# A change to a kernel

A Trainium2 kernel in raw Bass. Each change is traced through the code before it is run; then its result is given, and at the end why.

## The inputs

From the reference program:

~~~python
kernel_name = 'mk_flamingo_gated_d2_seqx_r8_6ca507'
~~~

The reference program's inputs, by name, type and shape:

~~~text
x: float32 [16, 128, 256]
ctx_2048: float32 [16, 128, 256]
mask_BxSx4224_bf0: bool [16, 128, 528]
g_xattn: float32 [2]
g_ffn: float32 [2]
L0_xattn_encoding: float32 [2, 1, 1, 256, 8]
L0_xattn_Wq: float32 [128, 128]
L0_xattn_bq: float32 [128]
L0_xattn_Wk: float32 [128, 128]
L0_xattn_bk: float32 [128]
L0_xattn_Wv: float32 [128, 128]
L0_xattn_bv: float32 [128]
L0_xattn_Wm: float32 [128, 128]
L0_xattn_bm: float32 [128]
L0_ffn_w1: float32 [1024, 256]
L0_ffn_w2: float32 [256, 1024]
L1_xattn_wq: float32 [256, 256]
L1_xattn_wk: float32 [256, 256]
L1_xattn_wv: float32 [256, 256]
L1_xattn_wo: float32 [256, 256]
L1_ffn_gate_w: float32 [8, 256]
L1_ffn_w_gate: float32 [8, 256, 176]
L1_ffn_w_up: float32 [8, 256, 176]
L1_ffn_w_down: float32 [8, 176, 256]
L1_ffn_sw_gate: float32 [256, 704]
L1_ffn_sw_up: float32 [256, 704]
L1_ffn_sw_down: float32 [704, 256]
L1_ffn_shared_gate_w: float32 [256, 1]
~~~

## The kernel

This version passes the check below. Parts that the changes do not touch are left out, as marked.

~~~python
from contextlib import ExitStack
import numpy as np
import concourse.bass as bass
from concourse import mybir
F32 = mybir.dt.float32
BF16 = mybir.dt.bfloat16
F16 = mybir.dt.float16
ALU = mybir.AluOpType
ACT = mybir.ActivationFunctionType
AX = mybir.AxisListType
P = 128
B = 16
D = 256
H, HD = 16, 8
INNER = 1024
E, I, IS = 8, 176, 704
HID = E * I + IS
NCH = -(-HID // P)
NCO = E + 1
GROUP = 4
NG = B // GROUP
EPS = 1e-5
# ... lines 23 to 29 stand in the diff
        self.rep = 2 * half + odd if rep is None else rep
    def plus(self, k):
        n = self.odd + k
        return At(self.half + n // 2, n % 2, self.rep + k)
    @property
    def b(self):
        return self.half * 2 + self.odd
    def count(self, per, more):
        return self.half * (2 * per) + (self.odd * per + more)
    def real(self):
        return 0 <= self.rep < B
def steps(eng, body, first, last, lead, tail, cut=None, between=None):
    for n in range(first, lead):
        body(At(n // 2, n % 2))
    marks = [lead] + [cut] * (cut is not None) + [B - tail]
    for k in range(len(marks) - 1):
        if k:
            between()
        with eng.Fori(marks[k] // 2, marks[k + 1] // 2) as half:
            body(At(half, 0, marks[k]))
            body(At(half, 1, marks[k] + 1))
    for n in range(B - tail, last):
        body(At(n // 2, n % 2))
def build(nc, a, out):
    ctx = ExitStack()
    with ctx:
        def sb(name, shape, dt=F32):
            return ctx.enter_context(nc.sbuf_tensor(name, shape, dt))
        def sem(name):
            return ctx.enter_context(nc.semaphore(name))
# ... lines 60 to 74 left out
        qst = first([2, H, D], BF16)
        kst = first([2, H, D], BF16)
        pT = first([8, 2 * D])
        vst = first([2, 2, H, 32])
        o_sb = first([4, D])
        first.at = 0
        wgu = first([2, 2 * HID])
        first.at = 0
        wd_hi = first([NCH, D], F16)
        wd_lo = first([NCH, D], F16)
        first.at = 2 * 2 * HID
        wd = first([NCH, D])
        wC = first([4, 2, D])
        second = Arena("second_arena", 2 * 2 * HID)
        w1 = second([2, INNER])
        w2 = second([8, D])
        second.at = 0
        wgu_hi = second([2, 2 * HID], F16)
        wgu_lo = second([2, 2 * HID], F16)
        third = Arena("third_arena", 9856)
        w1q = third([2, INNER], BF16)
        w2q = third([8, D], BF16)
        h1 = third([INNER])
        h2 = third([2, INNER])
        hr = third([2, INNER])
        hT = third([2, 8, P], BF16)
        third.at = 0
# ... lines 102 to 109 left out
        third.at = 0
# ... lines 111 to 116 left out
        third.at = 9 * 512
# ... lines 118 to 128 left out
        on = fourth([D])
        fourth.at = 0
# ... lines 131 to 133 left out
        xdT = fourth([2, 2, P])
        x_all = sb("x_all", [P, B, D])
        stat = sb("stat", [P, B, 2])
        bnst = sb("bnst", [P, 2, 6])
        agg = sb("agg", [P, 2])
        rstd = sb("rstd", [P, B])
        half_pow = sb("half_pow", [P, 2 * B])
        ident = sb("ident", [P, P])
        identb = sb("identb", [P, P], BF16)
        gates = sb("gates", [P, 4])
        tg = sb("tg", [P, 4])
# ... lines 145 to 148 left out
        smallA = sb("smallA", [P, 8])
        wA = sb("wA", [P, 6, P])
        rot = sb("rot", [P, 2, D])
# ... lines 152 to 154 left out
        nmT = sb("nmT", [16, 2, D], BF16)
        wsum = sb("wsum", [P, 2])
        onesf = sb("onesf", [P, P])
        wmean = sb("wmean", [P, 2])
        wscale = sb("wscale", [P, 2])
        tb = sb("tb", [P, 8, B])
# ... lines 161 to 164 left out
        dqw = sb("dqw", [P, 1])
# ... lines 166 to 170 left out
        wr = sb("wr", [P, 2, NCO])
        wmp = sb("wmp", [P, 2, 8])
# ... lines 173 to 183 stand in the diff
        s_wB = sem("ffn_weights_loaded")
        s_wC = sem("attention_weights_loaded")
        s_wD = sem("expert_weights_loaded")
        s_wS = sem("sel_loaded")
        s_b0 = sem("prepared_b")
        s_b1 = sem("prepared_b_scalar")
# ... lines 190 to 202 left out
        s_yB = sem("ffn_output_done")
# ... lines 204 to 210 stand in the diff
        s_xcTs = sem("xc_turned_stored")
# ... lines 212 to 231 left out
        s_xdTs = sem("xdT_stored")
        s_xr = sem("x_scaled")
        s_vb = sem("vector_step_b")
        s_ur = sem("vector_step_routing")
# ... lines 236 to 241 stand in the diff
        s_whi = sem("weights_high_parts")
        s_wlo = sem("weights_low_parts")
# ... lines 244 to 249 left out
        s_lg = sem("logits_done")
# ... lines 251 to 263 left out
        s_cst = sem("constants_loaded")
        s_ctx = [sem("ctx_loaded_even"), sem("ctx_loaded_odd")]
        s_prep = sem("prepared_by_vector")
        s_pool0 = sem("prepared_by_gpsimd")
        s_act0 = sem("prepared_by_scalar")
        s_bm = sem("bias_product_done")
        s_dve = sem("vector_step")
# ... lines 271 to 289 left out
        s_mx = [[sem(f"max_rows_loaded_{u}_{hf}") for hf in range(2)] for u in range(2)]
# ... lines 291 to 299 left out
        s_apart = {e: sem(f"apart_{n}") for n, e in enumerate(
# ... lines 301 to 303 left out
        s_xA = sem("x_updated_a")
        s_st_r = sem("stats_ready_a")
# ... lines 306 to 312 stand in the diff
        k_scr = [nc.dram_tensor(f"k_scratch_{u}", (2, NPART * HD, 8 * D), BF16).ap() for u in range(2)]
# ... lines 314 to 321 left out
        psYB = bank[6]
        psTx, psTp, psQK, psV, psO, psSc, psYC = bank[0:7]
        psTd = bank[7]
        psWm = bank[7]
        psG, psU, psC, acc = bank[4:6], bank[6:8], bank[0:2], pair[1][:, :]
        GU_PIECE, DN_PIECE = 2 * 2 * HID // 8, NCH * D // 8
# ... lines 328 to 338 left out
        class Chain:
            def __init__(self, eng, s):
                self.eng, self.s, self.n, self.base = eng, s, 0, 0
            def __call__(self, ins):
                ins.then_inc(self.s, 1)
                self.n += 1
                return ins
            def wait(self):
                self.eng.wait_ge(self.s, self.base + self.n)
        def apart(eng):
# ... lines 349 to 371 stand in the diff
                for hf in range(2):
                    sp.dma_start(scr[at.odd][hf].rearrange("(a d) (h n) -> (d h) a n", a=NPART, n=D),
                                 parts[64 * hf:64 * hf + 64, at.odd, w, :, :])\
                      .then_inc(written[at.odd], 16)
            def load_stack(at, hf):
                if at.rep >= 2:
                    sp.wait_ge(s_st, at.count(16, -32 + 8 * hf + 8))
# ... lines 379 to 383 left out
                sp.dma_start(kst[0:STACK, at.odd, heads, :],
                             k_scr[at.odd][hf].unsqueeze(0).to_broadcast([NPART, n, 8 * D]))\
                  .then_inc(s_stk[at.odd][hf], 16)
                for a_ in range(NPART):
                    sp.dma_start(qst[n * a_:n * a_ + n, at.odd, heads, :],
                                 q_scr[at.odd][hf, HD * a_:HD * a_ + HD].unsqueeze(0)
# ... lines 390 to 396 stand in the diff
                apart(sp)
# ... lines 398 to 408 left out
            def step(at):
                last, nxt, two, three = at.plus(-1), at.plus(1), at.plus(2), at.plus(3)
                if nxt.real():
                    load_stack(nxt, 1)
                if two.real():
                    write_parts(two, 0)
                if at.real():
                    load_max(at, 1)
                if last.real():
                    write_o(last)
                if two.real():
                    write_parts(two, 1)
                if last.real():
                    compact(last)
                if two.real():
                    load_stack(two, 0)
                if three.real():
# ... lines 426 to 434 stand in the diff
            sp.wait_ge(s_xA, B)
            sp.dma_start(wC[:, :, :, :], a["wC"]).then_inc(s_wC, 16)
# ... lines 437 to 443 stand in the diff
                if at.rep >= 2:
# ... lines 445 to 452 left out
            for g in range(NG):
                sp.wait_ge(s_yD, g + 1)
                sp.dma_start(out[GROUP * g:GROUP * g + GROUP].rearrange("b s d -> s b d"),
                             x_all[:, GROUP * g:GROUP * g + GROUP, :]).then_inc(s_out, 16)
            sp.wait_ge(s_out, 16 * NG)
# ... lines 458 to 473 stand in the diff
                    pool.wait_ge(written[at.odd], at.half * 32)
# ... lines 475 to 485 left out
                nc.gpsimd.tensor_tensor(parts[:, at.odd, w, 2, :], r, parts[:, at.odd, w, 1, :],
                                        ALU.subtract).then_inc(ready, 1)
            def divide(at):
                pool.wait_ge(s_rd, at.count(1, 1))
                if at.rep >= 1:
# ... lines 491 to 496 stand in the diff
                if at.plus(-2).real():
                    divide(at.plus(-2))
                if at.plus(3).real():
# ... lines 500 to 523 stand in the diff
                pool.wait_ge(s_vd, at.count(1, 1))
                if at.rep >= 2:
                    pool.wait_ge(s_xd, at.count(1, -1))
                nc.gpsimd.tensor_tensor(rstdd[:, at.odd:at.odd + 1], vard[:, at.odd:at.odd + 1],
                                        half_pow[:, 0:1], ALU.pow).then_inc(s_rsd, 1)
            steps(pool, rstd_d, 0, B, 2, 2)
        @block.scalar
# ... lines 531 to 536 stand in the diff
                    act.wait_ge(s_pv, at.count(4, h // 4 - 1))
                nc.scalar.activation(pT[:, h % 8, :], psST[h % 2][:, :], ACT.Exp,
                                     scale=float(HD) ** -0.5).then_inc(s_exp, 1)
# ... lines 540 to 546 left out
            def store_max(at, hf):
                act.wait_ge(s_mt, at.count(2, hf + 1))
                if at.rep >= 1:
                    last = at.plus(-1)
                    act.wait_ge(s_mx[last.odd][hf], last.half * 16 + 16)
                nc.scalar.activation(nmT[:, hf, :], psMb[0:16, 0:D], ACT.Copy).then_inc(s_me, 1)
            def store_v(at):
                act.wait_ge(s_v, at.count(1, 1))
                if at.rep == 0:
                    act.wait_ge(s_pool0, 5)
# ... lines 557 to 563 left out
            def step(at):
                nxt, last = at.plus(1), at.plus(-1)
                for slot in range(8):
                    if at.real():
                        exp(at, 2 * slot)
                        exp(at, 2 * slot + 1)
                    if slot == 0 and last.real():
                        store_o(last, 1)
                    if slot == 1 and at.real():
                        store_max(at, 1)
                    if slot == 3 and nxt.real():
                        store_v(nxt)
                    if slot == 4 and at.real():
                        store_o(at, 0)
                    if slot == 5 and nxt.real():
                        store_max(nxt, 0)
# ... lines 580 to 592 stand in the diff
                if at.rep >= 2:
# ... lines 594 to 597 left out
            def gelu(at):
# ... lines 599 to 601 left out
                nc.scalar.activation(h1[:, :], psH[at.odd], ACT.Gelu,
                                     scale=tb[:, 6, bass.ds(at.b, 1)]).then_inc(s_g1, 1)
            def gelu_again(at):
# ... lines 605 to 607 left out
                elif at.rep == 0:
                    act.wait_ge(s_b1, 2)
                nc.scalar.activation(h2[:, at.odd, :], h1[:, :], ACT.Gelu).then_inc(s_g2, 1)
            def squares(at):
                act.wait_ge(s_g2, at.count(1, 1))
                nc.scalar.activation(h1[:, :], h2[:, at.odd, :], ACT.Square,
                                     accum_out=ssq[:, at.odd:at.odd + 1]).then_inc(s_sq, 1)
# ... lines 615 to 636 left out
            def high_part(n, at, src, dst, size, scale):
                cols = bass.ds(at.count(size, -n * size), size)
                nc.scalar.activation(flat(dst)[:, cols], flat(src)[:, cols], ACT.Copy,
                                     scale=scale).then_inc(s_whi, 1)
            def act_c(at):
                nxt, two, old, older = at.plus(1), at.plus(2), at.plus(-2), at.plus(-3)
                if older.real():
                    act.wait_ge(s_lg, older.count(1, 1))
                    nc.scalar.activation(lg[:, bass.ds(older.b, 1), :].rearrange("p b e -> p (b e)"),
                                         psTd[:, D:D + NCO], ACT.Copy).then_inc(s_lgs, 1)
# ... lines 647 to 659 left out
                if two.real():
                    act.wait_ge(s_xcT, two.count(1, 1))
                    if two.rep >= 2:
                        act.wait_ge(s_vC, two.count(1, -1))
# ... lines 664 to 669 stand in the diff
                        act.wait_ge(s_yC, at.count(1, 0))
# ... lines 671 to 673 left out
                if nxt.real():
# ... lines 675 to 677 left out
                    nc.scalar.activation(pc[:, nxt.odd, :], psSc[:, 0:D], ACT.Exp,
                                         bias=smc[:, nxt.odd, 0:1], scale=float(D) ** -0.5,
                                         accum_out=smc[:, nxt.odd, 1:2]).then_inc(s_eC, 1)
                if old.real():
                    act.wait_ge(s_xdT, old.count(1, 1))
                    turned = psTd[:, 0:D].rearrange("p (c s) -> p c s", c=2)
                    nc.scalar.activation(xT_hi[:, :, bass.ds(old.b * P, P)], turned, ACT.Copy)
                    if old.rep >= 2:
                        act.wait_ge(s_xlo, old.count(1, -1))
# ... lines 687 to 698 stand in the diff
            act.wait_ge(s_rt, 1)
            nc.scalar.activation(rk[:, 0, :, :], rk[:, 0, :, :], ACT.Exp).then_inc(s_rta, 1)
            nc.scalar.activation(cf[:, :, E], lg[:, :, E], ACT.Exp, scale=-1.0).then_inc(s_rta, 1)
            def silu(g, c):
# ... lines 703 to 705 left out
                nc.scalar.activation(gs[0:n, slot(c), :], psG[slot(c)][0:n, :], ACT.Silu,
                                     scale=wsc[0:n, 0:1]).then_inc(s_si, 1)
# ... lines 708 to 727 left out
            high_hidden(NG - 1, NCH - 1)
# ... lines 729 to 738 stand in the diff
                    ins = nc.tensor.matmul(psM[:, w * D:w * D + D], wA[:, w, :], xn[:, at.odd, :],
# ... lines 740 to 753 left out
            def scores(at, n):
                hf, c, hg = n // 4, (n // 2) % 2, n % 2
                if n in (0, 4):
                    pe.wait_ge(s_stk[at.odd][hf], at.half * 64 + 64)
                if at.rep > 0 or n >= 2:
                    pe.wait_ge(s_max, at.count(8, n - 1))
# ... lines 760 to 767 stand in the diff
                for c in range(2):
                    ins = nc.tensor.transpose(psMb[0:16, c * P:c * P + P],
                                              npart[:, hf, c, :, :].rearrange("p a h -> p (a h)"),
                                              identb[:, :])
                ins.then_inc(s_mt, 1)
            def shifted(at, h):
                if h in (0, 8):
                    pe.wait_ge(s_mx[at.odd][h // 8], at.half * 16 + 16)
                if at.rep > 0 or h >= 2:
# ... lines 777 to 784 stand in the diff
                if g == 0:
# ... lines 786 to 802 left out
            def step(at):
                last, nxt, two, three = at.plus(-1), at.plus(1), at.plus(2), at.plus(3)
                old = at.plus(-2)
                for slot in range(8):
# ... lines 807 to 831 left out
                    if slot == 4:
                        if old.real():
# ... lines 834 to 837 left out
                            else:
                                pe.wait_ge(s_xA, at.count(1, -2))
# ... lines 840 to 842 left out
                    if slot == 5 and nxt.real():
                        if old.real():
                            pe.wait_ge(s_xA, old.count(1, 1))
# ... lines 846 to 854 left out
            project_q(At(0, 0))
            pe.wait_ge(s_qu, 1)
# ... lines 857 to 868 stand in the diff
                if at.rep >= 1:
# ... lines 870 to 901 left out
            def step_b(at):
                last, old, two = at.plus(-1), at.plus(-2), at.plus(2)
                if two.real():
                    turn_x(two)
                if old.real():
                    output(old)
                if last.real():
                    turn_h(last)
                if two.real():
                    hidden(two)
            step_b(At(-1, 0))
            step_b(At(-1, 1))
            steps(pe, step_b, 0, B + 2, 4, 4)
            pe.wait_ge(s_xB, B)
            pe.wait_ge(s_wC, 32)
# ... lines 917 to 928 stand in the diff
                        pe.wait_ge(s_qkCs, nxt.count(1, 0))
# ... lines 930 to 937 left out
                if last.real():
# ... lines 939 to 941 left out
                    for e in range(2):
# ... lines 943 to 948 stand in the diff
# ... lines 949 to 1062 left out
            pe.wait_ge(s_wlo, 8)
# ... lines 1064 to 1069 left out
            down(NG - 1, NCH - 2)
# ... lines 1071 to 1089 stand in the diff
            nc.vector.tensor_copy(identb[:, :], ident[:, :])
            nc.vector.tensor_scalar(wA[:, 5, :], wA[:, 5, :], tg[:, 0:1], None, ALU.mult)\
              .then_inc(s_prep, 1)
# ... lines 1093 to 1100 stand in the diff
                nc.vector.tensor_scalar(xn[:, at.odd, :], x_all[:, bass.ds(at.b, 1), :].rearrange("p b d -> p (b d)"),
                                        stat[:, bass.ds(at.b, 1), 0], rstd[:, bass.ds(at.b, 1)],
                                        ALU.subtract, ALU.mult).then_inc(s_xn, 1)
# ... lines 1104 to 1112 left out
            def maximum(at, n):
                hf, c, hg = n // 4, (n // 2) % 2, n % 2
# ... lines 1115 to 1121 left out
            def split_max(at, hf):
                dve.wait_ge(s_max, at.count(8, 4 * hf + 4))
# ... lines 1124 to 1140 left out
            def statistics(at):
# ... lines 1142 to 1152 left out
                nc.vector.tensor_scalar(stat[:, bass.ds(at.b, 1), :].rearrange("p b d -> p (b d)"),
                                        agg[:, :], 0.0, None, ALU.add).then_inc(s_st_r, 1)
            def step(at):
                old, nxt, two, three = at.plus(-2), at.plus(1), at.plus(2), at.plus(3)
                for slot in range(8):
                    if slot == 0 and at.real():
                        split_max(at, 1)
                    if nxt.real():
                        maximum(nxt, slot)
                    if slot == 0 and two.real():
                        rotate(two, 1, s_k, s_ku, s_kp)
                    if slot == 1 and old.real():
                        invert(old)
                    if slot == 4:
                        if nxt.real():
                            split_max(nxt, 0)
                        if old.real():
                            update(old)
                    if slot == 5:
                        if three.real():
                            normalise(three)
                        if old.real():
                            statistics(old)
                    if slot == 6 and three.real():
                        rotate(three, 0, s_q, s_qu, s_qp)
# ... lines 1178 to 1207 stand in the diff
            v.wait()
            v(tt(tb[:, 5, :], tb[:, 2, :], tb[:, 4, :], ALU.mult))
            v(tt(tb[:, 0, :], tb[:, 4, :], rstd[:, :], ALU.mult))
            v.wait()
# ... lines 1212 to 1238 stand in the diff
                if at.rep >= 1:
                    dve.wait_ge(s_xi, at.count(1, 0))
                ts(xr[:, :], xb(at), stat[:, bass.ds(at.b, 1), 0], tb[:, 7, bass.ds(at.b, 1)],
                   ALU.subtract, ALU.mult).then_inc(s_xr, 1)
# ... lines 1243 to 1248 left out
            def update_b(at):
                dve.wait_ge(s_yB, at.count(1, 1))
                nc.vector.scalar_tensor_tensor(xb(at), psYB[:, 0:D], tq[:, at.odd, 7:8], xb(at),
                                               ALU.mult, ALU.add).then_inc(s_xB, 1)
# ... lines 1253 to 1266 left out
            def step_b(at):
# ... lines 1268 to 1302 left out
                if here:
                    dve.wait_ge(s_tq, at.count(6, 5))
# ... lines 1305 to 1310 stand in the diff
                                    ALU.mult, ALU.mult))
                if here:
# ... lines 1313 to 1315 left out
                    ts(hr[:, at.odd, :], h2[:, at.odd, :], col(6), ROUND, ALU.mult, ALU.add)\
                        .then_inc(s_hi, 1)
            step_b(At(-2, 1))
# ... lines 1319 to 1328 stand in the diff
                   rstd[:, bass.ds(at.b, 1)], ALU.subtract, ALU.mult).then_inc(s_xc, 1)
            def step_c(at):
                last, nxt, three = at.plus(-1), at.plus(1), at.plus(3)
                old, older = at.plus(-2), at.plus(-3)
# ... lines 1333 to 1341 left out
                if last.real():
                    dve.wait_ge(s_yC, last.count(1, 1))
                    dve.wait_ge(s_rC, last.count(1, 1))
                    nc.vector.scalar_tensor_tensor(xb(last), psYC[:, 0:D], smc[:, last.odd, 3:4],
                                                   xb(last), ALU.mult, ALU.add).then_inc(s_xC, 1)
# ... lines 1347 to 1404 left out
            def largest_weights():
# ... lines 1406 to 1419 left out
                ts(wsc[:, 5:6], wsc[:, 6:7], wsc[:, 1:2], None, ALU.mult).then_inc(s_d0, 1)
            def normal_d(at):
# ... lines 1422 to 1424 left out
                ts(xd[:, at.odd, :], xb(at), stat[:, bass.ds(at.b, 1), 0],
                   rstdd[:, at.odd:at.odd + 1], ALU.subtract, ALU.mult).then_inc(s_xd, 1)
# ... lines 1427 to 1434 left out
            u.wait()
            wide = lambda t: t.unsqueeze(2).to_broadcast([P, B, E])
            tt(rk[:, 0, :, :], l8, wide(den[:, :]), ALU.subtract).then_inc(s_rt, 1)
            dve.wait_ge(s_rta, 2)
            other = rk[:, 0, :, :].unsqueeze(2).to_broadcast([P, B, E, E])
# ... lines 1440 to 1451 stand in the diff
            u(nc.vector.tensor_reduce(rk[:, 1, :, :], cm[0], AX.X, ALU.add))
            u.wait()
            u(ts(rk[:, 1, :, :], rk[:, 1, :, :], 2.0, None, ALU.is_lt))
            u.wait()
            u(tt(rk[:, 2, :, :], rk[:, 0, :, :], rk[:, 1, :, :], ALU.mult))
            u.wait()
            u(nc.vector.tensor_reduce(den[:, :], rk[:, 2, :, :], AX.X, ALU.add))
            u.wait()
            u(nc.vector.reciprocal(den[:, :], den[:, :]))
            u.wait()
            u(tt(cf[:, :, 0:E], rk[:, 2, :, :], wide(den[:, :]), ALU.mult))
            u(ts(cf[:, :, E], cf[:, :, E], 1.0, None, ALU.add))
            u.wait()
            u(nc.vector.reciprocal(cf[:, :, E], cf[:, :, E]))
            u.wait()
            u(ts(cf[:, :, :], cf[:, :, :], tg[:, 3:4], None, ALU.mult))
            u.wait()
            u(nc.vector.tensor_copy(cfp[:, :, 0, :], cf[:, :, :]))
            u.wait()
            u(tt(cfr[:, :, :], cf[:, :, :], cfp[:, :, 0, :], ALU.subtract))
            u.wait()
            u(nc.vector.tensor_copy(cfp[:, :, 1, :], cfr[:, :, :]))
            u.wait()
# ... lines 1475 to 1509 left out
def host_arrays(i):
# ... lines 1511 to 1515 left out
    wq, wk, wv, wm = (f(f"L0_xattn_{n}") for n in ("Wq", "Wk", "Wv", "Wm"))
# ... lines 1517 to 1524 left out
    wgu = np.concatenate([flat(f("L1_ffn_w_gate")), f("L1_ffn_sw_gate"),
                          flat(f("L1_ffn_w_up")), f("L1_ffn_sw_up")], 1)
    wd = np.zeros((NCH * P, D), np.float32)
    wd[:HID] = np.concatenate([f("L1_ffn_w_down").reshape(E * I, D), f("L1_ffn_sw_down")], 0)
# ... lines 1529 to 1535 stand in the diff
        "ctxT": f("ctx_2048").transpose(0, 2, 1),
        "wgu": chunks(wgu), "wd": chunks(wd),
        "wr": chunks(np.concatenate([f("L1_ffn_gate_w").T, f("L1_ffn_shared_gate_w")], 1)),
        "sel": sel, "tri": tri,
# ... lines 1540 to 1556 left out
~~~

## The check

Each version is built for the chip and then run in the instruction-level simulator with its race detector on. The run must end, and the outputs must be finite and agree with the reference within bounds. A version can fail by a data race, a semaphore race, a deadlock, NaN or inf, wrong values, a read of memory that it has not written, or a refusal by the build. The simulator fills memory that was never written with NaN and refuses most reads of bytes that still belong to an earlier tile.

## Change 1, to the kernel above

~~~diff
--- before.py
+++ after.py
@@ -23,7 +23,7 @@
 ROUND = 1.5 * 2.0 ** 23
 NPART = 3
 STACK = NPART * NPART * HD
-MAXROW = 96
+ONES = float(np.array([0x3F803F80], np.uint32).view(np.float32)[0])
 class At:
     def __init__(self, half, odd, rep=None):
         self.half, self.odd = half, odd
@@ -173,11 +173,11 @@
         wmax = sb("wmax", [P, 2])
         wmaxr = sb("wmaxr", [1, 2])
         wsc = sb("wsc", [P, 8])
-        vard = sb("vard", [P, 2])
+        vard = sb("vard", [P, 4])
         rstdd = sb("rstdd", [P, 2])
         lg = sb("lg", [P, B, NCO])
         rk = sb("rk", [P, 4, B, E])
-        tri = sb("tri", [P, 2, E * E])
+        tri = sb("tri", [P, E * E])
         cf = sb("cf", [P, B, NCO])
         cfr = sb("cfr", [P, B, NCO])
         cfp = sb("cfp", [P, B, 3, NCO], BF16)
@@ -204,7 +204,6 @@
         s_xB = sem("x_updated_b")
         s_bnB = sem("bn_stats_done_b")
         s_stB = sem("stats_ready_b")
-        s_c0 = sem("prepared_c")
         s_kv = [sem("ctx_keys_loaded_even"), sem("ctx_keys_loaded_odd")]
         s_xc = sem("xc_ready")
         s_xcT = sem("xc_turned")
@@ -236,6 +235,8 @@
         s_ws = sem("weights_summed")
         s_c1 = sem("max_found_c")
         s_r0 = sem("sum_inverted_step")
+        s_vB = sem("variance_ready_b")
+        s_rsB = sem("rstd_ready_b")
         s_vd = sem("variance_ready_d")
         s_rsd = sem("rstd_ready_d")
         s_wmp = sem("weight_maxima_of_pieces")
@@ -306,7 +307,7 @@
         s_out = sem("stored")
         block = ctx.enter_context(nc.Block())
         CONST_DMAS = 6
-        PB_RSTD, PB_NORM, PB_DONE = 1, 2, 3
+        PB_DONE = 3
         PD_COMBINED, PD_ROW, PD_SCALES = 1, 2, 6
         RT_DONE = 2
         q_scr = [nc.dram_tensor(f"q_scratch_{u}", (2, NPART * HD, 8 * D), BF16).ap() for u in range(2)]
@@ -349,23 +350,27 @@
             eng.sem_inc(s_apart[eng.engine], 1)
         @block.sync
         def _(sp):
-            for g in range(4):
+            def load_x(g):
                 sp.dma_start(x_all[:, 4 * g:4 * g + 4, :],
                              a["x"][4 * g:4 * g + 4].rearrange("b s d -> s b d")).then_inc(s_x[g], 16)
-            sp.dma_start(wA[:, :, :], a["wA"]).then_inc(s_cst, 16)
-            sp.dma_start(rot[:, :, :], a["rot"]).then_inc(s_cst, 16)
-            sp.dma_start(smallA[:, :], a["smallA"]).then_inc(s_cst, 16)
-            sp.dma_start(ident[:, :], a["ident"]).then_inc(s_cst, 16)
-            sp.dma_start(gates[:, 0:2], a["g_xattn"].partition_broadcast(P)).then_inc(s_cst, 16)
-            sp.dma_start(gates[:, 2:4], a["g_ffn"].partition_broadcast(P)).then_inc(s_cst, 16)
-            sp.dma_start(w1, a["w1"]).then_inc(s_wB, 16)
-            sp.dma_start(w2, a["w2"]).then_inc(s_wB, 16)
             def load_ctx(at):
                 if at.rep >= 2:
                     sp.wait_ge(s_v, at.count(1, -1))
                     apart(sp)
                 sp.dma_start(ctx_in[:, at.odd, :], a["ctx"][bass.ds(at.b, 1)]
                              .rearrange("b s d -> (b s) d")).then_inc(s_ctx[at.odd], 16)
+            load_x(0)
+            sp.dma_start(smallA[:, :], a["smallA"]).then_inc(s_cst, 16)
+            sp.dma_start(wA[:, :, :], a["wA"]).then_inc(s_cst, 16)
+            sp.dma_start(rot[:, :, :], a["rot"]).then_inc(s_cst, 16)
+            sp.dma_start(ident[:, :], a["ident"]).then_inc(s_cst, 16)
+            sp.dma_start(gates[:, 0:2], a["g_xattn"].partition_broadcast(P)).then_inc(s_cst, 16)
+            sp.dma_start(gates[:, 2:4], a["g_ffn"].partition_broadcast(P)).then_inc(s_cst, 16)
+            load_ctx(At(0, 0))
+            for g in range(1, 4):
+                load_x(g)
+            sp.dma_start(w1, a["w1"]).then_inc(s_wB, 16)
+            sp.dma_start(w2, a["w2"]).then_inc(s_wB, 16)
             def write_parts(at, w):
                 scr, ready, written = ((q_scr, s_qp, s_qw), (k_scr, s_kp, s_kw))[w]
                 sp.wait_ge(ready, at.count(1, 1))
@@ -390,7 +395,7 @@
                                  .to_broadcast([NPART, HD, 8 * D])).then_inc(s_stk[at.odd][hf], 16)
             def load_max(at, hf):
                 sp.wait_ge(s_me, at.count(2, hf + 1))
-                sp.dma_start(qst[MAXROW:MAXROW + 2, at.odd, 8 * hf:8 * hf + 8, :], nmT[:, hf, :])\
+                sp.dma_start(qst[STACK:STACK + 2, at.odd, 8 * hf:8 * hf + 8, :], nmT[:, hf, :])\
                   .then_inc(s_mx[at.odd][hf], 16)
             def write_o(at):
                 sp.wait_ge(s_oe, at.count(2, 2))
@@ -426,9 +431,7 @@
                     load_ctx(three)
                 if nxt.real():
                     load_max(nxt, 0)
-            load_ctx(At(0, 0))
-            sp.wait_ge(s_prep, 1)
-            sp.wait_ge(s_pool0, 6)
+            sp.wait_ge(s_pool0, 1)
             step(At(-1, 0))
             step(At(-1, 1))
             steps(sp, step, 0, B + 1, 4, 4)
@@ -437,7 +440,7 @@
             sp.dma_start(wr[:, :, :], a["wr"]).then_inc(s_wC, 16)
             sp.dma_start(wgu[:, :, :], a["wgu"]).then_inc(s_wD, 16)
             sp.dma_start(wd[:, :, :], a["wd"]).then_inc(s_wD, 16)
-            sp.dma_start(tri[:, :, :], a["tri"].partition_broadcast(P)).then_inc(s_wD, 16)
+            sp.dma_start(tri[:, :], a["tri"].partition_broadcast(P)).then_inc(s_wD, 16)
             sp.wait_ge(s_xB, B)
             sp.dma_start(self_, a["sel"]).then_inc(s_wS, 16)
             def load_keys(at):
@@ -458,16 +461,20 @@
         @block.gpsimd
         def _(pool):
             ch = Chain(pool, s_pool0)
+            ch(nc.gpsimd.memset(kst[64:96, :, :, :].bitcast(F32), ONES))
+            ch.wait()
             ch(nc.gpsimd.memset(half_pow[:, 0:B], -0.5))
             ch(nc.gpsimd.memset(half_pow[:, B:2 * B], 0.5))
             nc.gpsimd.memset(onesf[:, :], 1.0)
-            ch(nc.gpsimd.memset(vst[:, :, :, :, 0:8], 0.0))
             ch(nc.gpsimd.memset(vst[:, :, :, :, 8:16], 1.0))
             ch(nc.gpsimd.memset(vst[:, :, :, :, 16:32], 0.0))
-            ch(nc.gpsimd.memset(qst[:, :, :, :].bitcast(F32), 0.0))
             ch.wait()
-            pool.wait_ge(s_prep, 2)
-            ch(nc.gpsimd.tensor_tensor(rstd[:, :], rstd[:, :], half_pow[:, 0:B], ALU.pow))
+            def power_of_variance(batches, after):
+                pool.wait_ge(s_prep, after)
+                n = batches.stop - batches.start
+                nc.gpsimd.tensor_tensor(rstd[:, batches], rstd[:, batches], half_pow[:, 0:n],
+                                        ALU.pow).then_inc(s_pool0, 1)
+            power_of_variance(slice(0, 4), 1)
             def split(at, w, used, ready, written):
                 pool.wait_ge(used, at.count(1, 1))
                 if at.rep >= 2:
@@ -491,6 +498,13 @@
                     pool.wait_ge(s_wm, at.count(1, 0))
                 nc.gpsimd.tensor_tensor(on[:, :], oc[:, 0, :], rden, ALU.mult)\
                   .then_inc(s_on, 1)
+            def norms(batches, after):
+                pool.wait_ge(s_b0, after)
+                n = batches.stop - batches.start
+                nc.gpsimd.tensor_tensor(rstd[:, batches], rstd[:, batches], half_pow[:, 0:n],
+                                        ALU.pow)
+                nc.gpsimd.tensor_tensor(tb[:, 3, batches], tb[:, 3, batches],
+                                        half_pow[:, B:B + n], ALU.pow).then_inc(s_pool0, 1)
             def step(at):
                 if at.plus(2).real():
                     split(at.plus(2), 1, s_ku, s_kp, s_kw)
@@ -500,24 +514,29 @@
                     split(at.plus(3), 0, s_qu, s_qp, s_qw)
             split(At(0, 0), 0, s_qu, s_qp, s_qw)
             step(At(-1, 0))
+            power_of_variance(slice(4, B), 4)
             step(At(-1, 1))
-            steps(pool, step, 0, B + 2, 4, 4)
-            pool.wait_ge(s_b0, PB_RSTD)
-            nc.gpsimd.tensor_tensor(rstd[:, :], rstd[:, :], half_pow[:, 0:B], ALU.pow)\
-              .then_inc(s_pool0, 1)
-            pool.wait_ge(s_b0, PB_NORM)
-            nc.gpsimd.tensor_tensor(tb[:, 3, :], tb[:, 3, :], half_pow[:, B:2 * B], ALU.pow)\
-              .then_inc(s_pool0, 1)
+            steps(pool, step, 0, B + 1, 4, 4)
+            norms(slice(0, B - 1), 1)
+            step(At(B // 2, 1))
+            norms(slice(B - 1, B), 2)
+            def rstd_b(at):
+                pool.wait_ge(s_vB, at.count(1, 1))
+                apart(pool)
+                nc.gpsimd.tensor_tensor(rstd[:, bass.ds(at.b, 1)], vard[:, 2 + at.odd:3 + at.odd],
+                                        half_pow[:, 0:1], ALU.pow).then_inc(s_rsB, 1)
             def norm_b(at):
                 pool.wait_ge(s_sq, at.count(1, 1))
                 if at.rep >= 2:
                     pool.wait_ge(s_hi, at.count(1, -1))
                 nc.gpsimd.tensor_tensor(nrm[:, at.odd:at.odd + 1], ssq[:, at.odd:at.odd + 1],
                                         half_pow[:, B:B + 1], ALU.pow).then_inc(s_nr, 1)
-            steps(pool, norm_b, 0, B, 2, 2)
-            pool.wait_ge(s_c0, 1)
-            nc.gpsimd.tensor_tensor(rstd[:, :], rstd[:, :], half_pow[:, 0:B], ALU.pow)\
-              .then_inc(s_pool0, 1)
+            def step_b(at):
+                if at.real():
+                    norm_b(at)
+                if at.plus(-3).real():
+                    rstd_b(at.plus(-3))
+            steps(pool, step_b, 0, B + 3, 4, 4)
             pool.wait_ge(s_wS, 16)
             nc.gpsimd.tensor_copy(sel, self_).then_inc(s_sel, 1)
             def rstd_d(at):
@@ -531,6 +550,13 @@
         def _(act):
             act.wait_ge(s_cst, 16 * CONST_DMAS)
             nc.scalar.activation(tg[:, :], gates[:, :], ACT.Tanh).then_inc(s_act0, 1)
+            act.wait_ge(s_wB, 32)
+            nc.scalar.activation(h2[:, :, :], w1[:, :, :], ACT.Abs, accum_out=wsum[:, 0:1])\
+              .then_inc(s_b1, 1)
+            act.wait_ge(s_b1, 1)
+            nc.scalar.activation(h2[:, :, :].rearrange("p c i -> p (c i)"),
+                                 w2[:, :, :].rearrange("p c i -> p (c i)"), ACT.Abs,
+                                 accum_out=wsum[:, 1:2]).then_inc(s_b1, 1)
             def exp(at, h):
                 act.wait_ge(s_st, at.count(16, h + 1))
                 if at.rep > 0 or h >= 8:
@@ -580,13 +606,6 @@
             step(At(-1, 1))
             steps(act, step, 0, B + 1, 2, 2)
             act.wait_ge(s_xA, B)
-            act.wait_ge(s_wB, 32)
-            nc.scalar.activation(h2[:, :, :], w1[:, :, :], ACT.Abs, accum_out=wsum[:, 0:1])\
-              .then_inc(s_b1, 1)
-            act.wait_ge(s_b1, 1)
-            nc.scalar.activation(h2[:, :, :].rearrange("p c i -> p (c i)"),
-                                 w2[:, :, :].rearrange("p c i -> p (c i)"), ACT.Abs,
-                                 accum_out=wsum[:, 1:2]).then_inc(s_b1, 1)
             act.wait_ge(s_b0, PB_DONE)
             def store_xiT(at):
                 act.wait_ge(s_xiT, at.count(1, 1))
@@ -664,6 +683,12 @@
                     nc.scalar.activation(xcT[:, two.odd, :, :],
                                          psTx[:, 0:D].rearrange("p (c s) -> p c s", c=2),
                                          ACT.Copy).then_inc(s_xcTs, 1)
+                if 8 <= at.rep < 12:
+                    high_part(8, at, wgu, wgu_hi, 2 * GU_PIECE, wsc[:, 2:3])
+                elif 12 <= at.rep < 16:
+                    if at.rep == 12:
+                        act.wait_ge(s_wlo, 4)
+                    high_part(12, at, wd, wd_hi, 2 * DN_PIECE, wsc[:, 3:4])
                 if at.real():
                     act.wait_ge(s_oC, at.count(1, 1))
                     if at.rep >= 1:
@@ -687,12 +712,6 @@
                         act.wait_ge(s_lg, old.count(1, -1))
                     nc.scalar.activation(xdT[:, old.odd, :, :], turned, ACT.Copy)\
                       .then_inc(s_xdTs, 1)
-                if 8 <= at.rep < 12:
-                    high_part(8, at, wgu, wgu_hi, 2 * GU_PIECE, wsc[:, 2:3])
-                elif 12 <= at.rep < 16:
-                    if at.rep == 12:
-                        act.wait_ge(s_wlo, 4)
-                    high_part(12, at, wd, wd_hi, 2 * DN_PIECE, wsc[:, 3:4])
             act_c(At(-1, 0))
             act_c(At(-1, 1))
             steps(act, act_c, 0, B + 3, 4, 4, 8, lambda: act.wait_ge(s_d0, PD_SCALES))
@@ -729,10 +748,10 @@
         @block.tensor
         def _(pe):
             pe.wait_ge(s_cst, 16 * CONST_DMAS)
-            pe.wait_ge(s_prep, 3)
+            pe.wait_ge(s_prep, 2)
             nc.tensor.matmul(psM[:, 0:1], wA[:, 5, :], smallA[:, 6:7], start=True, stop=True)\
               .then_inc(s_bm, 1)
-            pe.wait_ge(s_prep, 4)
+            pe.wait_ge(s_prep, 3)
             def project_q(at):
                 pe.wait_ge(s_xn, at.count(1, 1))
                 for w in range(2):
@@ -760,8 +779,8 @@
                 for i in range(4):
                     h = 8 * hf + 4 * hg + i
                     ins = nc.tensor.matmul(psS[n % 2][:, i * D:i * D + D],
-                                           qst[0:MAXROW, at.odd, h, c * P:c * P + P],
-                                           kst[0:MAXROW, at.odd, h, :], start=True, stop=True)
+                                           qst[0:STACK, at.odd, h, c * P:c * P + P],
+                                           kst[0:STACK, at.odd, h, :], start=True, stop=True)
                 ins.then_inc(s_s, 1)
             def turn_max(at, hf):
                 pe.wait_ge(s_sp, at.count(2, hf + 1))
@@ -777,8 +796,8 @@
                     pe.wait_ge(s_exp, at.count(16, h - 1))
                 for c in range(2):
                     ins = nc.tensor.matmul(psST[h % 2][:, c * D:c * D + D],
-                                           kst[0:MAXROW + 2, at.odd, h, c * P:c * P + P],
-                                           qst[0:MAXROW + 2, at.odd, h, :], start=True, stop=True)
+                                           kst[0:STACK + 2, at.odd, h, c * P:c * P + P],
+                                           qst[0:STACK + 2, at.odd, h, :], start=True, stop=True)
                 ins.then_inc(s_st, 1)
             def values(at, g):
                 pe.wait_ge(s_exp, at.count(16, 4 * g + 4))
@@ -857,12 +876,12 @@
             project_k(At(0, 0))
             pe.wait_ge(s_ku, 1)
             project_q(At(0, 1))
+            pe.wait_ge(s_b1, 2)
+            nc.tensor.matmul(psYB[:, 0:2], onesf[:, :], wsum[:, :], start=True, stop=True)\
+              .then_inc(s_ws, 1)
             step(At(-1, 1))
             steps(pe, step, 0, B + 2, 4, 4)
             pe.wait_ge(s_xA, B)
-            pe.wait_ge(s_b1, 2)
-            nc.tensor.matmul(psYB[:, 0:2], onesf[:, :], wsum[:, :], start=True, stop=True)\
-              .then_inc(s_ws, 1)
             pe.wait_ge(s_b0, PB_DONE)
             def turn_x(at):
                 pe.wait_ge(s_xi, at.count(1, 1))
@@ -917,12 +936,6 @@
             def step_c(at):
                 last, nxt, two = at.plus(-1), at.plus(1), at.plus(2)
                 old, older = at.plus(-2), at.plus(-3)
-                if older.real():
-                    pe.wait_ge(s_xdTs, older.count(1, 1))
-                    for c in range(2):
-                        ins = nc.tensor.matmul(psTd[:, D:D + NCO], xdT[:, older.odd, c, :],
-                                               wr[:, c, :], start=(c == 0), stop=(c == 1))
-                    ins.then_inc(s_lg, 1)
                 if nxt.real():
                     pe.wait_ge(s_xcTs, nxt.count(1, 1))
                     if nxt.rep >= 1:
@@ -943,6 +956,12 @@
                         ins = nc.tensor.matmul(psYC[:, 0:D], oTc[:, e, :], wC[:, 3, e, :],
                                                start=(e == 0), stop=(e == 1))
                     ins.then_inc(s_yC, 1)
+                if older.real():
+                    pe.wait_ge(s_xdTs, older.count(1, 1))
+                    for c in range(2):
+                        ins = nc.tensor.matmul(psTd[:, D:D + NCO], xdT[:, older.odd, c, :],
+                                               wr[:, c, :], start=(c == 0), stop=(c == 1))
+                    ins.then_inc(s_lg, 1)
                 if nxt.real():
                     if nxt.rep >= 1:
                         pe.wait_ge(s_vCs, nxt.count(1, 0))
@@ -1071,19 +1090,20 @@
             down(NG - 1, NCH - 1)
         @block.vector
         def _(dve):
-            nc.vector.memset(kst[:, :, :, :].bitcast(F32), 0.0).then_inc(s_dve, 1)
-            dve.wait_ge(s_dve, 1)
-            nc.vector.memset(kst[MAXROW:MAXROW + 2, :, :, :], 1.0).then_inc(s_prep, 1)
-            for b in range(B):
+            def statistics_of_input(b):
                 if b % 4 == 0:
                     dve.wait_ge(s_x[b // 4], 16)
                 nc.vector.bn_stats(bnst[:, b % 2, :], x_all[:, b, :]).then_inc(s_dve, 1)
-                dve.wait_ge(s_dve, 2 + 2 * b)
+                dve.wait_ge(s_dve, 2 * b + 1)
                 nc.vector.bn_aggr(stat[:, b, :], bnst[:, b % 2, :]).then_inc(s_dve, 1)
-            n = 1 + 2 * B
-            dve.wait_ge(s_dve, n)
-            nc.vector.tensor_scalar(rstd[:, :], stat[:, :, 1], EPS, None, ALU.add)\
-              .then_inc(s_prep, 1)
+            def add_eps(batches):
+                dve.wait_ge(s_dve, 2 * batches.stop)
+                nc.vector.tensor_scalar(rstd[:, batches], stat[:, batches, 1], EPS, None, ALU.add)\
+                  .then_inc(s_prep, 1)
+            n = 2 * B
+            for b in range(4):
+                statistics_of_input(b)
+            add_eps(slice(0, 4))
             dve.wait_ge(s_cst, 16 * CONST_DMAS)
             dve.wait_ge(s_act0, 1)
             nc.vector.tensor_scalar(rot[:, 1, :], rot[:, 1, :], smallA[:, 4:5], None, ALU.mult)
@@ -1093,8 +1113,10 @@
             dve.wait_ge(s_bm, 1)
             nc.vector.scalar_tensor_tensor(tgbm[:, :], smallA[:, 5:6], tg[:, 0:1], psM[:, 0:1],
                                            ALU.mult, ALU.add).then_inc(s_prep, 1)
-            dve.wait_ge(s_prep, 4)
-            dve.wait_ge(s_pool0, 7)
+            dve.wait_ge(s_prep, 3)
+            dve.wait_ge(s_pool0, 6)
+            v = Chain(dve, s_vb)
+            tt, ts = nc.vector.tensor_tensor, nc.vector.tensor_scalar
             def normalise(at):
                 if at.rep >= 2:
                     dve.wait_ge(s_q, at.count(1, -1))
@@ -1178,30 +1200,52 @@
             normalise(At(0, 0))
             normalise(At(0, 1))
             rotate(At(0, 0), 0, s_q, s_qu, s_qp)
+            for b in range(4, 10):
+                statistics_of_input(b)
             rotate(At(0, 0), 1, s_k, s_ku, s_kp)
+            for b in range(10, B):
+                statistics_of_input(b)
+            add_eps(slice(4, B))
             rotate(At(0, 1), 0, s_q, s_qu, s_qp)
+            dve.wait_ge(s_ws, 1)
+            v(ts(wmean[:, :], psYB[:, 0:2], 1.0 / (INNER * D), EPS, ALU.mult, ALU.max))
+            v.wait()
+            v(nc.vector.reciprocal(wscale[:, :], wmean[:, :]))
+            v(ts(dqw[:, :], wmean[:, 1:2], tg[:, 2:3], 1.0 / 127.0, ALU.mult, ALU.mult))
+            v.wait()
+            both = [(w1.rearrange("p c i -> p (c i)"), w1q.rearrange("p c i -> p (c i)")),
+                    (w2.rearrange("p c i -> p (c i)"), w2q.rearrange("p c i -> p (c i)"))]
+            for k, (w, wq) in enumerate(both):
+                v(ts(w, w, wscale[:, k:k + 1], ROUND, ALU.mult, ALU.add))
+            v.wait()
+            for w, wq in both:
+                v(ts(w, w, ROUND, 1.0, ALU.subtract, ALU.min))
+            v.wait()
+            for w, wq in both:
+                v(ts(wq, w, -1.0, None, ALU.max))
             step(At(-1, 1))
-            steps(dve, step, 0, B + 2, 4, 4)
-            v = Chain(dve, s_vb)
-            tt, ts = nc.vector.tensor_tensor, nc.vector.tensor_scalar
-            dve.wait_ge(s_st_r, B)
+            dve.wait_ge(s_pool0, 7)
+            steps(dve, step, 0, B + 1, 4, 4)
             mean, var = stat[:, :, 0], stat[:, :, 1]
-            ts(rstd[:, :], var, EPS, None, ALU.add).then_inc(s_b0, 1)
-            v(nc.vector.tensor_reduce(tb[:, 0, :], x_all[:, :, :], AX.X, ALU.max))
-            v(nc.vector.tensor_reduce(tb[:, 1, :], x_all[:, :, :], AX.X, ALU.min))
+            def spread_of_x(batches):
+                dve.wait_ge(s_st_r, batches.stop)
+                ts(rstd[:, batches], var[:, batches], EPS, None, ALU.add)
+                ts(tb[:, 3, batches], var[:, batches], float(D), None, ALU.mult).then_inc(s_b0, 1)
+                dve.wait_ge(s_xA, batches.stop)
+                v(nc.vector.tensor_reduce(tb[:, 0, batches], x_all[:, batches, :], AX.X, ALU.max))
+                v(nc.vector.tensor_reduce(tb[:, 1, batches], x_all[:, batches, :], AX.X, ALU.min))
+            spread_of_x(slice(0, B - 1))
+            step(At(B // 2, 1))
+            spread_of_x(slice(B - 1, B))
             v.wait()
             v(tt(tb[:, 0, :], tb[:, 0, :], mean, ALU.subtract))
             v(tt(tb[:, 1, :], mean, tb[:, 1, :], ALU.subtract))
             v.wait()
-            dve.wait_ge(s_pool0, 8)
+            dve.wait_ge(s_pool0, 9)
             v(tt(tb[:, 0, :], tb[:, 0, :], tb[:, 1, :], ALU.max))
-            v(tt(tb[:, 3, :], var, rstd[:, :], ALU.mult))
+            v(tt(tb[:, 3, :], tb[:, 3, :], rstd[:, :], ALU.mult))
             v.wait()
             v(tt(tb[:, 2, :], tb[:, 0, :], rstd[:, :], ALU.mult))
-            v(tt(tb[:, 4, :], tb[:, 3, :], rstd[:, :], ALU.mult))
-            v.wait()
-            ts(tb[:, 3, :], tb[:, 4, :], float(D), None, ALU.mult).then_inc(s_b0, 1)
-            dve.wait_ge(s_pool0, 9)
             v(ts(tb[:, 3, :], tb[:, 3, :], 1e-12, None, ALU.max))
             v.wait()
             v(nc.vector.reciprocal(tb[:, 4, :], tb[:, 3, :]))
@@ -1212,27 +1256,12 @@
             v(ts(tb[:, 5, :], tb[:, 5, :], float(D) ** 0.5, EPS, ALU.mult, ALU.max))
             v.wait()
             v(nc.vector.reciprocal(tb[:, 7, :], tb[:, 5, :]))
+            ts(tb[:, 6, :], tb[:, 5, :], wmean[:, 0:1], 1.0 / 127.0, ALU.mult, ALU.mult)
             v.wait()
             v(tt(tb[:, 7, :], tb[:, 7, :], tb[:, 0, :], ALU.mult))
             v.wait()
-            v(ts(tb[:, 7, :], tb[:, 7, :], 127.0 * float(D) ** 0.5, None, ALU.mult))
-            dve.wait_ge(s_ws, 1)
-            v(ts(wmean[:, :], psYB[:, 0:2], 1.0 / (INNER * D), EPS, ALU.mult, ALU.max))
-            v.wait()
-            v(nc.vector.reciprocal(wscale[:, :], wmean[:, :]))
-            v(ts(tb[:, 6, :], tb[:, 5, :], wmean[:, 0:1], 1.0 / 127.0, ALU.mult, ALU.mult))
-            v(ts(dqw[:, :], wmean[:, 1:2], tg[:, 2:3], 1.0 / 127.0, ALU.mult, ALU.mult))
-            v.wait()
-            dve.wait_ge(s_wB, 32)
-            for n, (w, wq) in enumerate(((w1, w1q), (w2, w2q))):
-                w, wq = (t.rearrange("p c i -> p (c i)") for t in (w, wq))
-                v(ts(w, w, wscale[:, n:n + 1], ROUND, ALU.mult, ALU.add))
-                v.wait()
-                v(ts(w, w, ROUND, 1.0, ALU.subtract, ALU.min))
-                v.wait()
-                v(ts(wq, w, -1.0, None, ALU.max))
-            v.wait()
-            ts(tb[:, 1, :], tb[:, 0, :], 1.0, None, ALU.mult).then_inc(s_b0, 1)
+            ts(tb[:, 7, :], tb[:, 7, :], 127.0 * float(D) ** 0.5, None, ALU.mult).then_inc(s_b0, 1)
+            dve.wait_ge(s_b0, PB_DONE)
             def xb(at):
                 return x_all[:, bass.ds(at.b, 1), :].rearrange("p b d -> p (b d)")
             def scale_x(at):
@@ -1305,6 +1334,10 @@
                     nc.vector.reciprocal(col(5), col(4)).then_inc(s_t5, 1)
                 if old.real():
                     stats_3(old, s_bnB, s_stB)
+                    if old.rep >= 2:
+                        dve.wait_ge(s_rsB, old.count(1, -1))
+                    ts(vard[:, 2 + old.odd:3 + old.odd], agg[:, 1:2], EPS, None, ALU.add)\
+                        .then_inc(s_vB, 1)
                 if here:
                     dve.wait_ge(s_t5, at.count(1, 1))
                 scale(6, lambda: ts(col(6), col(5), col(2), 127.0 * float(INNER) ** 0.5,
@@ -1319,10 +1352,8 @@
             step_b(At(-1, 0))
             step_b(At(-1, 1))
             steps(dve, step_b, 0, B + 2, 4, 4)
-            dve.wait_ge(s_stB, B)
-            ts(rstd[:, :], var, EPS, None, ALU.add).then_inc(s_c0, 1)
-            dve.wait_ge(s_pool0, 10)
             def normal_c(at):
+                dve.wait_ge(s_rsB, at.count(1, 1))
                 if at.rep >= 2:
                     dve.wait_ge(s_xcT, at.count(1, -1))
                 ts(xc[:, at.odd, :], xb(at), stat[:, bass.ds(at.b, 1), 0],
@@ -1440,12 +1471,11 @@
             own = rk[:, 0, :, :].unsqueeze(3).to_broadcast([P, B, E, E])
             cm = [cmp_[:, n, :].rearrange("p (b e j) -> p b e j", b=B, e=E) for n in range(2)]
             cf2 = [cmp_[:, n, :].rearrange("p (b k) -> p b k", b=B) for n in range(2)]
-            tr = [tri[:, n, :].unsqueeze(1).to_broadcast([P, B, E * E]) for n in range(2)]
-            u(tt(cm[0], other, own, ALU.is_ge))
+            tr = tri[:, :].unsqueeze(1).to_broadcast([P, B, E * E])
+            u(tt(cm[0], other, own, ALU.is_equal))
             u(tt(cm[1], other, own, ALU.is_gt))
             u.wait()
-            u(tt(cf2[0], cf2[0], tr[0], ALU.mult))
-            u(tt(cf2[1], cf2[1], tr[1], ALU.mult))
+            u(tt(cf2[0], cf2[0], tr, ALU.mult))
             u.wait()
             u(tt(cmp_[:, 0, :], cmp_[:, 0, :], cmp_[:, 1, :], ALU.add))
             u.wait()
@@ -1529,7 +1559,7 @@
     expert = np.minimum(np.arange(NCH * P) // I, E)
     sel = np.tile(np.arange(NCO)[:, None] == expert[None, :], (3, 1)).astype(np.float32)
     j, e = np.arange(E)[None, :], np.arange(E)[:, None]
-    tri = np.stack([(j < e).ravel(), (j > e).ravel()]).astype(np.float32)
+    tri = (j < e).ravel().astype(np.float32)
     return {
         "w1": chunks(f("L0_ffn_w1").T), "w2": chunks(f("L0_ffn_w2").T),
         "wC": np.stack([chunks(f(f"L1_xattn_{n}").T) for n in ("wq", "wk", "wv", "wo")], 1),
~~~

### Trace

1. Hunks in order.
 - ONES replaces MAXROW.
 - vard grows to 4 columns, and tri shrinks to [P, 64].
 - s_c0 goes; s_vB and s_rsB arrive; the PB names shrink.
 - SP reorders its loads, and `load_max` targets qst rows 72:74.
 - Its start waits become `s_pool0, 1`.
 - Pool: ones go into kst[64:96], the zero fills of qst and vst[0:8] go, and rstd is powered in two ranges. `norms` runs in two ranges, and `rstd_b` is interleaved with `norm_b`.
 - Scalar: the Abs sums move to the front, and `high_part` moves up in `act_c`.
 - PE: s_prep values drop by one, K becomes 72 and 74, the wsum matmul into psYB (bank 6) moves to the prologue, and logits move after s_yC.
 - DVE: input statistics are split, weight quantization moves to the prologue, the spread is computed in two ranges, vard is written per batch, and `normal_c` waits s_rsB.
 - Routing uses is_equal with one tri, and the host tri is 1-D.

2. Are stack rows 72 and 73 written? STACK = 3*3*8 = 72. The word 0x3F803F80 is two bf16 ones. Pool fills kst partitions 64..95, a 32-partition block starting at 64, and increments s_pool0 to 1. SP runs `sp.wait_ge(s_pool0, 1)` before any `load_stack`, so rows 64..71 are overwritten afterwards and 72..95 stay one. `scores` reads 0:72. `shifted` reads 0:74, and its qst rows 72:74 come from `load_max` under `s_mx`. The qst zeros have no reader left: rows 74 and up are never addressed.

3. s_pool0 values: kst 1, half_pow 2 and 3, vst 4 and 5. `store_v` waits 5, which needs all five. Its target columns 0:8 are presumably what that copy fills; the line is left out. `power_of_variance(0:4)` gives 6, (4:16) gives 7, and the two `norms` give 8 and 9. DVE waits 6, 7, 9. The old wait at 10 left with its increment.

4. s_prep values: `add_eps(0:4)` 1, wA 2, tgbm 3, `add_eps(4:16)` 4. PE waits 2 then 3; Pool waits 1 then 4. All increments are on DVE in that order.

5. s_dve: batch b gives 2b+1 after bn_stats and 2b+2 after bn_aggr. b = 0: wait 1. b = 3: wait 7, then `add_eps` waits 8. b = 15: wait 31, then 32. `n = 2 * B` = 32 matches the final value now that the memset increment is gone. bnst[b%2] is rewritten only after the wait at b+1, which covers the aggregate of b. Whether `rotate` counts on s_dve lies in left-out lines.

6. Can the prologue lock? Pool runs split q 0 (s_qu 1), then step(-1,0): split k 0 (s_ku 1) and split q 1 (s_qu 2), then `power_of_variance(4:16)`. DVE issues rotate q0, rotate k0, `add_eps(4:16)`, rotate q1 without waiting for 7. Its wait for 7 comes after step(-1,1), whose `normalise(three)` uses batch 2, inside 0:4. DVE waits s_ws in between; that comes from PE after project_q(0,1) and s_b1 = 2. Scalar gives s_b1 after s_wB 32, which SP issued before any blocking wait. No cycle.

7. Quantizing early: the removed DVE wait on s_wB is covered by s_ws, since PE waited for both Abs reads of w1 and w2. Each in-place stage has a `v.wait()`, and dqw reads wmean after one. The loop variable is k, so n keeps 32. w1 and w2 sit in the second arena, whose printed other tenants are the later wgu_hi and wgu_lo.

8. h2, w1q and w2q are in the third arena, now written during the attention phase. Does another tenant at `third.at = 0` live in that phase? Those declarations are left out. The printed phase-A tiles sit elsewhere: qst, kst, pT, vst, o_sb in first, `on` in fourth. No overlap is shown.

9. psYB is bank 6. PE writes columns 0:2 right after project_q(0,1), with no wait for the rotation of that projection. If psM were bank 6, this would overwrite q or collide. The phase-A bank assignment is left out. Against a later phase-A user of bank 6: score n = 2 of batch 0 waits s_max 1, which DVE gives only after its psYB reads. Writes before that slot cannot be ruled out from print.

10. onesf has no increment, but the same Pool queue is strict FIFO and later increments reach DVE (6) and then PE through s_xn. The Trainium skill cautions that Pool cores are not mutually barred between instructions. Here `ch.wait()` and then s_pool0 6 follow two later memsets, each complete on all cores, and each core works in order.

11. Tail of phase A: `steps(dve, step, 0, B + 1, 4, 4)` ends at n = 16, whose old is batch 14, so s_st_r = s_xA = 15. The first spread waits 15 and 15. Pool ends n = 16 with divide(14), then `norms` at s_b0 1. Step 17 handles batch 15 on both sides; the second spread waits 16, s_b0 becomes 2. The last tb[7] write gives 3 = PB_DONE. The two engines meet without waiting on each other's later work.

12. Values: before, sqrt(D*var*rstd²); now sqrt(D*var)*rstd, equal. Each read of tb[3], tb[0], tb[5] follows a `v.wait()`. tb[6] is written before the tb[7] increment on the same FIFO, and Scalar waits PB_DONE.

13. Phase B: old.rep = 2 waits s_rsB 1, so column 2 is free. Old 15 waits 15. Pool step n does norm_b(n), rstd_b(n-3); DVE step n needs rstd_b(n-4), from Pool step n-1, which needs s_vB from DVE step n-2. Both advance. n reaches 18, so rstd_b(15) runs. `normal_c` waits b+1. stat[b] was written before vard on DVE, so s_rsB covers the removed s_stB wait. `apart(pool)` needs a Pool key in s_apart; its definition is left out.

14. Phase C: ACT step n opens with s_lg for n-3. PE step n now gives that after s_yC of n-1, whose ACT copy belongs to step n-1. No loop. PE also waits s_xdTs(older) before writing psTd. The ACT wait `s_wlo, 4` at rep 12 moves ahead of work on batches 12 and 13; the DVE low-part lines are left out, so where the fourth increment falls cannot be confirmed.

15. Routing: for j<e, equal plus greater is ≥; for j>e only greater; for j=e zero. The same ranks come out with tri of 64 values on both sides.

16. Weighing: every printed count agrees, and no printed line shows a fault. The riskiest new access is the early psYB matmul on bank 6; its read side is closed by `pe.wait_ge(s_max, ...)`, but its bank sharing with psM is not printed. Next come the early third-arena writes and the moved s_wlo wait. The forecast is a pass, with a race as the main alternative.

Verdict before the run: it passes the check (chance of passing: 66 in 100).

### Result

The version passed the check.

## Why change 1 passed

A near version failed with a data race:

~~~text
RaceCondition: Serialization hazard (Pool instruction with Q7 core 4 writing SBUF partitions 64-79 then Pool instruction with Q7 core 0 writing SBUF partitions 64-79): the earlier instruction is Pool instruction #6 and engine Pool is only synchronized with Pool instructions through #4 when the current instruction issues; two Q7 cores both reading, or both writing, the same 16 SBUF partitions at the same time can corrupt data and hang the Pool engine (seen on trn2 hardware). Make the Pool engine wait for the earlier instruction's completion before it issues the current one.
Earlier instruction:
[cut]
~~~

From that version to this one:

~~~diff
--- before.py
+++ after.py
@@ -432,5 +432,5 @@
                 if nxt.real():
                     load_max(nxt, 0)
-            sp.wait_ge(s_pool0, 3)
+            sp.wait_ge(s_pool0, 1)
             step(At(-1, 0))
             step(At(-1, 1))
@@ -462,7 +462,8 @@
         def _(pool):
             ch = Chain(pool, s_pool0)
+            ch(nc.gpsimd.memset(kst[64:96, :, :, :].bitcast(F32), ONES))
+            ch.wait()
             ch(nc.gpsimd.memset(half_pow[:, 0:B], -0.5))
             ch(nc.gpsimd.memset(half_pow[:, B:2 * B], 0.5))
-            ch(nc.gpsimd.memset(kst[64:96, :, :, :].bitcast(F32), ONES))
             nc.gpsimd.memset(onesf[:, :], 1.0)
             ch(nc.gpsimd.memset(vst[:, :, :, :, 8:16], 1.0))
~~~

The riskiest place is the first Pool instruction, `memset(kst[64:96, ...], ONES)`. The rule, as the core numbers in the message show, is that Q7 cores are counted from an operand's start partition, and two cores may not both write the same 16 partitions at once. A start at 64 gives partitions 64-79 to core 0; a tile starting at 0 gives them to core 4. The GPSIMD skill page adds that successive Pool instructions do not hold the cores back.

In the near version both `half_pow` memsets came before the `kst` memset with no wait between. The message has core 4 first, then core 0, on 64-79. The later one must be `kst`, the only printed Pool fill starting at 64. The earlier, #6, is likely the second `half_pow` memset, since Pool was synchronized only through #4.

Here `kst` comes first among the printed Pool instructions and `ch.wait()` holds the queue until it completes. The following printed fills start at partition 0 and so keep one core map. In the kernel before the change `kst` was filled on `nc.vector`, so this Pool pair did not exist.

The near version stopped on the checker's race. A chip run is not run; the message reports the hazard on trn2 hardware.

The trace in hindsight. The forecast was right, but the trace never met the risk that the near version exposes. Step 2 checked the rows of `kst` and step 3 its count of 1; neither asked what the `ch.wait()` right after that memset is for. Step 10 raised the unsynchronized Pool cores only for `onesf`.

One step is false. Step 13, "Old 15 waits 15": `old.count(1, -1)` for batch 15 is 14. Its conclusion stands.

Steps 5, 8, 9, 13 and 14 leaned on left-out lines: `rotate`, the third arena, the bank of psM, `apart`, and the low-part work. The pass settles for the simulator that no race, lock or wrong value arises there.

To carry over. When a Pool fill is moved onto a tile that starts at a nonzero partition, work out which Q7 core serves each 16 partitions in it and in its Pool neighbours, and look for a completion wait wherever the maps differ.
